# A change to a kernel

A Trainium2 kernel in Tile. Each change is traced through the code before it is run; then its result is given, and at the end why.

## The inputs

From the reference program:

~~~python
kernel_name = 'mk_cond_resid_d2_seqx_r2_c85c95'
~~~

The reference program's inputs, by name, type and shape:

~~~text
x: float32 [8, 512, 512]
cond_1024: float32 [8, 512]
L0_cond_base_layer: float32 [512, 512]
L0_cond_w1: float32 [512, 512]
L0_cond_b1: float32 [512]
L0_cond_w2: float32 [512, 8192]
L0_cond_b2: float32 [8192]
L0_cond_ln_g: float32 [512]
L0_cond_ln_b: float32 [512]
L1_cond_router_W: float32 [1024, 8]
L1_cond_router_bias: float32 [8]
L1_cond_w1: float32 [512, 1024]
L1_cond_w3: float32 [512, 1024]
L1_cond_w2: float32 [1024, 512]
L1_cond_W1e: float32 [8, 512, 512]
L1_cond_W2e: float32 [8, 512, 512]
~~~

## The kernel

This version passes the check below.

~~~python
from contextlib import ExitStack
import concourse.bass as bass
import concourse.tile as tile
from concourse import mybir
from concourse.masks import make_identity
from concourse._compat import with_exitstack
F32 = mybir.dt.float32
F16 = mybir.dt.float16
I32 = mybir.dt.int32
U32 = mybir.dt.uint32
AF = mybir.ActivationFunctionType
ALU = mybir.AluOpType
AX = mybir.AxisListType
P = 128
D = 512
NB = 8
NT = 32
NE = 8
HS = 1024
RANK = 8
NSLOT = 71
NFULL = 64
WHERE = 8
NST = 5
PRE = (0, 5, 3, 4, 1)
POST = (2, 6, 7)
LN_EPS = 1e-5
SX = 16.0
SBASE = 16.0
SXA = 64.0
SH = 64.0
SW = 1024.0
SZ = 4.0
SG = 0.25
PASSES = ((0, 0), (0, 1), (1, 0))
@with_exitstack
def cond_resid_kernel(
    ctx: ExitStack,
    tc: tile.TileContext,
    x: bass.AP,
    cond: bass.AP,
    base_layer: bass.AP,
    c_w1: bass.AP,
    c_b1: bass.AP,
    c_w2: bass.AP,
    c_b2: bass.AP,
    ln_g: bass.AP,
    ln_b: bass.AP,
    router_W: bass.AP,
    router_bias: bass.AP,
    s_w1: bass.AP,
    s_w3: bass.AP,
    s_w2: bass.AP,
    W1e: bass.AP,
    W2e: bass.AP,
    out: bass.AP,
):
    nc = tc.nc
    PSUM = bass.MemoryType.PSUM
    xf = x.flatten_outer_dims()
    cst = ctx.enter_context(tc.tile_pool(name="cst", bufs=1, side="left"))
    big = ctx.enter_context(tc.tile_pool(name="big", bufs=1, side="left"))
    dram = ctx.enter_context(tc.tile_pool(name="dram", bufs=1, space=bass.MemoryType.DRAM))
    ps = ctx.enter_context(tc.tile_pool(name="ps", bufs=1, space=PSUM))
    x2d = dram.tile([NT * P, 2 * D], F16, name="x2d")
    bd = dram.tile([NB * 4 * P, D], F32, name="bd")
    yd = dram.tile([NSLOT * P, D], F32, name="yd")
    def bank(tag, bufs, name, shape=(P, 512), dtype=F32):
        return ps.tile(list(shape), dtype, tag=tag, bufs=bufs, name=name)
    def split(hi, lo, src, scale, lo_engine=None):
        nc.scalar.activation(hi, src, AF.Copy, scale=scale)
        (lo_engine or nc.vector).scalar_tensor_tensor(lo, src, scale, hi, op0=ALU.mult, op1=ALU.subtract)
    identF = cst.tile([P, P], F32, name="identF")
    make_identity(nc, identF)
    bias8 = cst.tile([P, NE], F32, name="bias8")
    s_all = cst.tile([P, NT, NE], F32, name="s_all")
    r16 = cst.tile([P, 4, 16], F16, name="r16")
    tb = cst.tile([P, NB, NE], F32, name="tb")
    sl = cst.tile([P, 2, NT], U32, name="sl")
    gate = cst.tile([P, 2, NT], F32, name="gate")
    ids = cst.tile([P, NSLOT], U32, name="ids")
    eidx = cst.tile([1, NSLOT + 1], I32, name="eidx")
    xt = big.tile([P, NB, 4, 2, 4, P], F16, name="xt")
    ws1 = big.tile([P, 2, 4, HS], F16, name="ws1")
    ws3 = big.tile([P, 2, 4, HS], F16, name="ws3")
    ws2 = big.tile([P, 2, 8, D], F16, name="ws2")
    wk = ctx.enter_context(tc.tile_pool(name="wk", bufs=1, side="left", reuse_waits="tile"))
    w2e = xt.rearrange("p e t h c m -> p e (t h c m)").rearrange("p e (h c o) -> p e h c o", h=2, c=4)
    room = [w[:, h].rearrange("p c n -> p (c n)")[:, k * 2048 : (k + 1) * 2048] for w in (ws1, ws3) for h in range(2) for k in range(2)]
    w2st, w2hl = room[:NST], [v.rearrange("p (h w) -> p h w", h=2) for v in room[NST:]]
    w2st = [v.bitcast(F32) for v in w2st]
    ws2v = ws2.rearrange("p a f o -> p (a f o)")
    xbp = ws2v[:, 0 : NB * 4 * P].rearrange("p (b c m) -> p b c m", b=NB, c=4)
    y0a = ws2v[:, 4096:8192].bitcast(F32).rearrange("p (t o) -> p t o", t=4)
    def transposed(dst, src):
        nc.sync.dma_start_transpose(dst, src)
    def stile(tag, bufs, name, shape=(P, D), dtype=F32):
        return wk.tile(list(shape), dtype, tag=tag, bufs=bufs, name=name)
    def shared_blocks(blocks):
        prev = None
        def second(lo, hi):
            b, f, a, py, _ = prev
            for t in range(lo, hi):
                for i, (ha, hw) in enumerate(PASSES):
                    nc.tensor.matmul(
                        py[t],
                        a[:, ha, t * P : (t + 1) * P],
                        ws2[:, hw, f, :],
                        start=(f == 0 and i == 0),
                        stop=(f == 7 and i == 2),
                    )
        def finished():
            b, f, _, py, finish = prev
            if f == 7:
                for t in range(4):
                    finish(b, t, py[t])
        py = None
        for b, xsrc, finish in blocks:
            for f in range(8):
                pp = []
                for i, w in enumerate((ws1, ws3)):
                    pp.append(bank(("p1", "p3")[i], 1, f"pp{b}_{f}_{i}"))
                    n = 0
                    for c in range(4):
                        for hw, hx in PASSES:
                            nc.tensor.matmul(
                                pp[i],
                                w[:, hw, c, f * P : (f + 1) * P],
                                xsrc[:, :, hx, c, :],
                                start=(n == 0),
                                stop=(n == 11),
                            )
                            n += 1
                    yield b, f, i
                s = stile("s", 2, f"s{b}_{f}")
                nc.scalar.activation(s, pp[0], AF.Silu, scale=1.0 / SW)
                mark["dve"] = nc.vector.tensor_tensor(s, pp[1], s, op=ALU.mult)
                a = stile("aT", 2, f"a{b}_{f}", (P, 2, D), F16)
                split(a[:, 0, :], a[:, 1, :], s, SG / SW)
                if prev is not None:
                    second(0, 2)
                    yield b, f, 2
                    second(2, 4)
                    finished()
                    yield b, f, 3
                if f == 0:
                    py = [bank("py", 4, f"py{b}_{t}") for t in range(4)]
                prev = (b, f, a, py, finish)
        yield None
        second(0, 4)
        finished()
    mark = {}
    KS = 1.0 / (SG * SW * 3.0)
    spot = cst.tile([P, 1], F32, name="spot")
    def warm_table(func):
        nc.scalar.activation(spot, identF[:, 0:1], func)
    rest = {}
    def preload(b, t):
        if t < 4 and b != PRE[-1]:
            rest[b, t] = wtile("xg", 3, f"rest{b}_{t}", (P, 2 * D), F16)
            r0 = b * 512 + t * P
            nc.sync.dma_start(rest[b, t], x2d[r0 : r0 + P, :])
    def finish_pre(b, t, py):
        r0 = b * 512 + t * P
        acc = stile("fx", 3, f"facc{b}_{t}")
        if b == PRE[-1]:
            if t % 2:
                nc.scalar.activation(acc, py, AF.Copy, scale=KS)
            else:
                nc.vector.tensor_scalar_mul(acc, py, KS)
        else:
            xh = rest.pop((b, t))
            nc.vector.scalar_tensor_tensor(acc, py, KS, xh[:, 0:D], op0=ALU.mult, op1=ALU.add)
            nc.vector.tensor_tensor(acc, acc, xh[:, D : 2 * D], op=ALU.add)
            preload(b, t + 2)
        nc.sync.dma_start(bd[r0 : r0 + P, :], acc)
    with ExitStack() as c12:
        p12 = c12.enter_context(tc.tile_pool(name="p12", bufs=1, side="right", reuse_waits="tile"))
        identH = p12.tile([P, P], F16, name="identH")
        nc.vector.tensor_copy(identH, identF)
        y0r = p12.tile([P, 2, 4, D], F32, name="y0r")
        def y0_of(b, t):
            if b == 0:
                return y0a[:, t, :]
            if b < 3:
                return y0r[:, b - 1, t, :]
            return early(b + 3)[:, t, :]
        b1sb = p12.tile([P, 4], F32, name="b1sb")
        rwsb = p12.tile([P, 8, NE], F32, name="rwsb")
        b2sb = p12.tile([P, 2, 4, RANK], F32, name="b2sb")
        bw = p12.tile([P, 2, 4, D], F16, name="bw")
        def early(b):
            v = xt[:, b].rearrange("p t h c m -> p (t h c m)").bitcast(F32)
            return v.rearrange("p (c o) -> p c o", c=4)
        def base_weights(c):
            st = early(5)[:, c, :]
            nc.sync.dma_start(st, base_layer[c * P : (c + 1) * P, :])
            d = st[:, c * P : (c + 1) * P]
            nc.vector.scalar_tensor_tensor(d, identF, 2.0, d, op0=ALU.mult, op1=ALU.add)
            split(bw[:, 0, c, :], bw[:, 1, c, :], st, SBASE)
        def x_load(b, h):
            xs = p12.tile([P, 2, D], F32, tag="stg", bufs=4, name=f"xs{b}_{h}")
            r0 = b * 512 + h * 256
            nc.sync.dma_start(xs, xf[r0 : r0 + 256, :].rearrange("(t p) c -> p t c", p=P))
            return xs
        def x_turn(b, t, xs):
            pt = bank(("tr", "rs")[t % 2], 1, f"xp{b}_{t}", (P, 4, P))
            for c in range(4):
                nc.tensor.transpose(pt[:, c, :], xs[:, c * P : (c + 1) * P], identF)
            split(xt[:, b, t, 0], xt[:, b, t, 1], pt, SX)
        def x_block(b):
            for h in range(2):
                xs = x_load(b, h)
                for i in range(2):
                    x_turn(b, 2 * h + i, xs[:, i, :])
        def base_mm(po, b, t, stop):
            n = 0
            for c in range(4):
                for hx, hb in PASSES:
                    nc.tensor.matmul(
                        po,
                        xt[:, b, t, hx, c, :],
                        bw[:, hb, c, :],
                        start=(n == 0),
                        stop=(stop and n == 11),
                    )
                    n += 1
        def base_block(b):
            for t in range(4):
                po = bank(("p1", "p3")[t % 2], 1, f"pb{b}_{t}")
                base_mm(po, b, t, True)
                nc.scalar.activation(y0_of(b, t), po, AF.Copy, scale=1.0 / (SX * SBASE))
        ones8 = p12.tile([NB, P], F32, name="ones8")
        nc.vector.memset(ones8, 1.0)
        opening = c12.enter_context(ExitStack())
        opening.enter_context(
            tc.manual_schedule(engines={mybir.EngineType.DVE, mybir.EngineType.Activation})
        )
        cond_sb = p12.tile([NB, D], F32, tag="x2", bufs=2, name="cond_sb")
        gb = w2hl[-1][:NB].rearrange("p h w -> p (h w)").bitcast(F32).rearrange("p (a d) -> p a d", a=2)
        warm_table(AF.Sqrt)
        for t in range(4):
            xs = p12.tile([P, D], F32, tag="stg", bufs=4, name=f"xs0_{t}")
            nc.sync.dma_start(xs, xf[t * P : (t + 1) * P, :])
            base_weights(t)
            if t == 0:
                nc.sync.dma_start(cond_sb, cond)
                nc.sync.dma_start(gb[:, 0, :], ln_g[None, :].to_broadcast([NB, D]))
                nc.sync.dma_start(gb[:, 1, :], ln_b[None, :].to_broadcast([NB, D]))
            x_turn(0, t, xs)
            if t == 2:
                cT = p12.tile([P, 2, 4, NB], F32, name="cT")
                pct = bank("py", 4, "pct", (P, 2, 4, NB))
                for i, src in enumerate((ae, cond_sb)):
                    for c in range(4):
                        nc.tensor.transpose(pct[:, i, c, :], src[:, c * P : (c + 1) * P], identF[:NB, :NB])
                nc.vector.tensor_copy(cT, pct)
            if t == 1:
                stats = p12.tile([NB, 6], F32, name="stats")
                nc.vector.bn_stats(stats, cond_sb)
                mv = p12.tile([NB, 2], F32, name="mv")
                nc.vector.bn_aggr(mv, stats)
                ve = p12.tile([NB, 1], F32, name="ve")
                nc.vector.tensor_scalar_add(ve, mv[:, 1:2], LN_EPS)
                rec = p12.tile([NB, 1], F32, name="rec")
                nc.vector.reciprocal(rec, ve)
                rs0 = p12.tile([NB, 1], F32, name="rs0")
                nc.scalar.activation(rs0, rec, AF.Sqrt)
                warm_table(AF.Gelu)
                tn = p12.tile([NB, 1], F32, name="tn")
                nc.vector.tensor_mul(tn, rs0, rs0)
                nc.vector.tensor_mul(tn, tn, ve)
                nc.vector.tensor_scalar(tn, tn, -0.5, 1.5, op0=ALU.mult, op1=ALU.add)
                rs = p12.tile([NB, 1], F32, name="rs")
                nc.vector.tensor_mul(rs, rs0, tn)
                ae = p12.tile([NB, D], F32, tag="x2", bufs=2, name="ae")
                nc.vector.tensor_scalar(ae, cond_sb, mv[:, 0:1], rs, op0=ALU.subtract, op1=ALU.mult)
                nc.vector.tensor_mul(ae, ae, gb[:, 0, :])
                nc.vector.tensor_add(ae, ae, gb[:, 1, :])
        w1st = early(7)
        for h in range(2):
            nc.sync.dma_start(
                w1st[:, 2 * h : 2 * h + 2, :],
                c_w1[h * 256 : (h + 1) * 256, :].rearrange("(c p) j -> p c j", p=P),
            )
        with nc.allow_non_contiguous_dma(reason="small vectors"):
            nc.sync.dma_start(b1sb, c_b1.rearrange("(c p) -> p c", p=P))
        pht = bank("py", 4, "pht", (P, 4, NB))
        for j in range(4):
            for c in range(4):
                nc.tensor.matmul(
                    pht[:, j, :],
                    w1st[:, c, j * P : (j + 1) * P],
                    cT[:, 0, c, :],
                    start=(c == 0),
                    stop=(c == 3),
                )
        hF = p12.tile([P, 4, NB], F32, name="hF")
        opening.close()
        for j in range(4):
            nc.scalar.activation(hF[:, j, :], pht[:, j, :], AF.Gelu, bias=b1sb[:, j : j + 1])
        h16 = p12.tile([P, 4, 16], F16, name="h16")
        split(h16[:, :, 0:8], h16[:, :, 8:16], hF, SH)
        x_block(1)
        with nc.allow_non_contiguous_dma(reason="small vectors"):
            nc.sync.dma_start(rwsb, router_W.rearrange("(c p) e -> p c e", p=P))
            nc.sync.dma_start(b2sb, c_b2.rearrange("(a c p r) -> p a c r", a=2, p=P, r=RANK))
        nc.sync.dma_start(bias8, router_bias[None, :].to_broadcast([P, NE]))
        split(r16[:, :, 0:8], r16[:, :, 8:16], rwsb[:, 0:4, :], SW)
        ptl = bank("py", 4, "ptl", (NB, NE))
        for c in range(4):
            nc.tensor.matmul(
                ptl, cT[:, 1, c, :], rwsb[:, 4 + c, :], start=(c == 0), stop=(c == 3)
            )
        tl = p12.tile([NB, NE], F32, name="tl")
        nc.vector.tensor_copy(tl, ptl)
        tld = p12.tile([NB, NB, NE], F32, name="tld")
        nc.vector.tensor_tensor(
            tld,
            tl[:, None, :].to_broadcast([NB, NB, NE]),
            identF[:NB, :NB, None].to_broadcast([NB, NB, NE]),
            op=ALU.mult,
        )
        ptb = bank("py", 4, "ptb", (P, NB, NE))
        nc.tensor.matmul(ptb, ones8, tld, start=True, stop=True)
        nc.vector.tensor_copy(tb, ptb)
        pxw = [bank("py", 4, f"pxw{a}", (P, 4, RANK, 16)) for a in range(2)]
        xab = [p12.tile([P, 4 * RANK, NB], F32, tag="sz", bufs=6, name=f"xab{a}") for a in range(2)]
        xap = p12.tile([P, NB, 4, 64], F16, name="xap")
        nc.gpsimd.memset(xap.rearrange("p b c m -> p (b c m)").bitcast(F32), 0.0)
        nc.gpsimd.memset(xbp.rearrange("p b c m -> p (b c m)").bitcast(F32), 0.0)
        zero = xbp.rearrange("p b c m -> p (b c m)").bitcast(F32).rearrange("p (n o) -> p n o", o=D)
        for i in range(NFULL, NSLOT, 4):
            n = min(4, NSLOT - i)
            nc.sync.dma_start(
                yd[i * P : (i + n) * P, :].rearrange("(n p) o -> p n o", p=P), zero[:, :n, :]
            )
        xbt = p12.tile([P, NB, D], F16, name="xbt")
        def w2_piece(n):
            a, ch, kc = n // 16, (n // 4) % 4, n % 4
            st, wh = w2st[n % NST], w2hl[n % (8 - NST)]
            c0 = a * 4096 + ch * 1024
            nc.sync.dma_start(st, c_w2[kc * P : (kc + 1) * P, c0 : c0 + 1024])
            split(wh[:, 0, :], wh[:, 1, :], st, SW)
            for r in range(RANK):
                for hw in range(2):
                    nc.tensor.matmul(
                        pxw[a][:, ch, r, :],
                        wh[:, hw, :].rearrange("p (d r) -> p r d", r=RANK)[:, r, :],
                        h16[:, kc, :],
                        start=(ch == 0 and kc == 0 and r == 0 and hw == 0),
                        stop=(ch == 3 and kc == 3 and r == RANK - 1 and hw == 1),
                        skip_group_check=True,
                    )
        def w2_end(a):
            xr = p12.tile([P, 4 * RANK, NB], F32, tag="x2", bufs=2, name=f"xr{a}")
            nc.vector.tensor_reduce(
                xr, pxw[a].rearrange("p c r (h b) -> p (c r) b h", h=2), AX.X, ALU.add
            )
            nc.vector.scalar_tensor_tensor(
                xab[a],
                xr,
                1.0 / (SH * SW),
                b2sb[:, a].rearrange("p c r -> p (c r)")[:, :, None].to_broadcast([P, 4 * RANK, NB]),
                op0=ALU.mult,
                op1=ALU.add,
            )
            v = xab[a].rearrange("p (c r) b -> p b c r", c=4)
            dst = (xap, xbp)[a]
            hi = dst[:, :, :, 0:8]
            nc.scalar.activation(hi, v, AF.Copy, scale=SXA)
            lo = dst[:, :, :, 8:16] if a == 0 else dst[:, :, :, 16:24]
            for c in range(4):
                nc.vector.scalar_tensor_tensor(
                    lo[:, :, c], v[:, :, c], SXA, hi[:, :, c], op0=ALU.mult, op1=ALU.subtract
                )
            if a == 0:
                for g in (16, 32):
                    nc.vector.tensor_copy(dst[:, :, :, g : g + 16], dst[:, :, :, 0:16])
            else:
                for g in (8, 32, 40):
                    nc.vector.tensor_copy(dst[:, :, :, g : g + 8], hi)
                nc.vector.tensor_copy(dst[:, :, :, 24:32], lo)
                nc.vector.tensor_copy(dst[:, :, :, 64:128], dst[:, :, :, 0:64])
                for b in range(NB):
                    pt = bank(("tr", "rs")[b % 2], 1, f"xbtp{b}", (P, 4, P), F16)
                    for c in range(4):
                        nc.tensor.transpose(pt[:, c, :], xbp[:, b, c, :], identH)
                    nc.vector.tensor_copy(xbt[:, b, :], pt.rearrange("p c o -> p (c o)"))
        szs = {}
        def lowrank_z(b, tag="py", bufs=4):
            pz = bank(tag, bufs, f"pz{b}")
            for c in range(4):
                for hx in range(2):
                    nc.tensor.matmul(
                        pz[64 * hx : 64 * hx + 64, :],
                        xap[:, b, c, :],
                        xt[:, b, :, hx, c, :],
                        start=(c == 0),
                        stop=(c == 3),
                    )
            szs[b] = sz = p12.tile([P, 512], F16, tag="sz", bufs=6, name=f"sz{b}")
            k = SZ / (SX * SXA)
            nc.scalar.activation(sz, pz, AF.Copy, scale=k)
            for lo in (32, 96):
                v = slice(lo, lo + 32)
                nc.vector.scalar_tensor_tensor(
                    sz[v, :], pz[v, :], k, sz[v, :], op0=ALU.mult, op1=ALU.subtract
                )
        for b in range(5):
            if b:
                x_block(b + 1)
            for n in range(8 * b - 1 if b else 0, 8 * b + 7):
                if n < 32:
                    w2_piece(n)
                    if n == 15:
                        w2_end(0)
                    if n == 31:
                        w2_end(1)
            base_block(b)
        lowrank_z(0)
        lowrank_z(5)
        def x2_tile(b, t, fused, tag="tr", po=None):
            if po is None:
                po = bank(tag, 1, f"pl{b}_{t}")
                if fused:
                    base_mm(po, b, t, False)
            nc.tensor.matmul(po, szs[b][:, t * P : (t + 1) * P], xbt[:, b, :], start=not fused, stop=True)
            xh = p12.tile([P, 2, D], F16, tag="x2h", bufs=3, name=f"x2h{b}_{t}")
            if fused:
                split(xh[:, 0, :], xh[:, 1, :], po, 1.0 / (SX * SBASE))
            else:
                x2 = p12.tile([P, D], F32, tag="x2", bufs=2, name=f"x2_{b}_{t}")
                nc.vector.scalar_tensor_tensor(
                    x2, po, 1.0 / (SZ * SXA), y0_of(b, t), op0=ALU.mult, op1=ALU.add
                )
                split(xh[:, 0, :], xh[:, 1, :], x2, 1.0)
            r0 = b * 512 + t * P
            xh = xh.rearrange("p h c -> p (h c)")
            transposed(xt[:, b, t].rearrange("p h c m -> p (h c) m"), xh)
            nc.sync.dma_start(x2d[r0 : r0 + P, :], xh)
        def scores(b, t):
            for c in range(4):
                for hx in range(2):
                    nc.tensor.matmul(
                        prt[:, b, t, :],
                        xt[:, b, t, hx, c, :],
                        r16[:, c, :],
                        start=(c == 0 and hx == 0),
                        stop=(c == 3 and hx == 1),
                    )
            if t == 3:
                lg = s_all[:, 4 * b : 4 * b + 4, :]
                nc.vector.tensor_reduce(
                    lg, prt[:, b].rearrange("p t (h e) -> p t e h", h=2), AX.X, ALU.add
                )
                nc.vector.scalar_tensor_tensor(
                    lg,
                    lg,
                    1.0 / SW,
                    tb[:, b : b + 1, :].to_broadcast([P, 4, NE]),
                    op0=ALU.mult,
                    op1=ALU.add,
                )
        def x_late(b, t):
            xs = p12.tile([P, D], F32, tag="stg", bufs=4, name=f"xs{b}_{t}")
            r0 = b * 512 + t * P
            nc.sync.dma_start(xs, xf[r0 : r0 + P, :])
            xh = p12.tile([P, 2, D], F16, tag="x2h", bufs=3, name=f"xh{b}_{t}")
            split(xh[:, 0, :], xh[:, 1, :], xs, SX)
            transposed(
                xt[:, b, t].rearrange("p h c m -> p (h c) m"), xh.rearrange("p h c -> p (h c)")
            )
        def load_shared(n):
            st = p12.tile([P, 1024], F32, tag="stg", bufs=4, name=f"wst{n}")
            if n < 8:
                w, dst, c = (s_w1, ws1, n) if n < 4 else (s_w3, ws3, n - 4)
                nc.sync.dma_start(st, w[c * P : (c + 1) * P, :])
                split(dst[:, 0, c, :], dst[:, 1, c, :], st, SW)
            else:
                f = 2 * (n - 8)
                sv = st.rearrange("p (f o) -> p f o", f=2)
                nc.sync.dma_start(
                    sv, s_w2[f * P : (f + 2) * P, :].rearrange("(f p) o -> p f o", p=P)
                )
                split(ws2[:, 0, f : f + 2, :], ws2[:, 1, f : f + 2, :], sv, SW)
        pls = [bank("py", 4, f"pl5_{t}") for t in range(2)]
        for t in range(2):
            base_mm(pls[t], 5, t, False)
        ctx.enter_context(tc.manual_schedule(engines={mybir.EngineType.PE}))
        for t in range(4):
            x2_tile(0, t, False, ("tr", "rs", "p1", "p3")[t])
        for n in range(12):
            load_shared(n)
        pls += [bank("py", 4, f"pl5_{t}") for t in range(2, 4)]
        for t in range(2, 4):
            base_mm(pls[t], 5, t, False)
        for t in range(4):
            x2_tile(5, t, True, po=pls[t])
        for b, tag in ((3, "tr"), (4, "rs"), (1, "p3"), (2, "tr")):
            lowrank_z(b, tag, 1)
        prt = bank("rs", 1, "prt", (P, NB, 4, 16))
        steps = []
        for b, fused in ((3, False), (4, False), (1, False), (2, False), (6, True), (7, True)):
            if fused:
                steps.append((lowrank_z, b, "tr", 1))
            steps += [(x2_tile, b, t, fused) for t in range(4)]
        late = [(x_late, b, t) for b in (6, 7) for t in range(4)]
        waiting = [(b, t) for b in (0, 5) for t in range(4)]
        fresh = []
        flow = shared_blocks([(b, xt[:, b], finish_pre) for b in PRE])
        for b, f, place in flow:
            if place == 0 and f > 0 or (f, place) == (0, 1) or f == 7:
                for w in waiting:
                    scores(*w)
                waiting, fresh = fresh, []
            if steps:
                step, *args = steps.pop(0)
                step(*args)
                if step is x2_tile:
                    fresh.append(args[:2])
            if len(steps) <= 17 and late:
                step, *args = late.pop(0)
                step(*args)
            if (f, place) == (7, 3):
                break
        for w in waiting + fresh:
            scores(*w)
    p3 = ctx.enter_context(tc.tile_pool(name="p3", bufs=1, side="right", reuse_waits="tile"))
    w1t = p3.tile([P, NE, 2, 4, D], F16, name="w1t")
    w1v = w1t.rearrange("p e h c o -> p e (h c o)")
    def wtile(tag, bufs, name, shape=(P, D), dtype=F32):
        return p3.tile(list(shape), dtype, tag=tag, bufs=bufs, name=name)
    def dispatch():
        spare = w1v[:, 6:8].rearrange("p e n -> p (e n)")
        A, B = (
            spare[:, n : n + 1024].bitcast(F32).rearrange("p (a n) -> p a n", a=2)
            for n in (5120, 6144)
        )
        C = spare[:, 7168:8192].rearrange("p (a n) -> p a n", a=4)
        made = [0]
        def scratch(n, dtype, c=w1v[:, 3]):
            k = n * (1 if dtype == F16 else 2)
            made[0] += k
            v = c[:, made[0] - k : made[0]]
            return v if dtype == F16 else v.bitcast(dtype)
        iotaI, tokI = scratch(P, I32), scratch(NT, I32)
        iotaF, tokF, iotaH = scratch(P, F32), scratch(NT, F32), scratch(P, F16)
        ones, tri = scratch(P, F16), scratch(P, F16)
        idf = scratch(2 * NT, F32).rearrange("p (t k) -> p t k", k=2)
        d8 = scratch(6 * NE, F32).rearrange("p (i e) -> p i e", e=NE)
        n8 = scratch(NE, I32)
        nc.gpsimd.iota(iotaI, pattern=[[1, P]], base=0, channel_multiplier=0)
        nc.gpsimd.iota(tokI, pattern=[[P, NT]], base=-2048, channel_multiplier=1)
        nc.vector.tensor_copy(iotaF, iotaI)
        nc.vector.tensor_copy(iotaH, iotaI)
        nc.vector.tensor_copy(tokF, tokI)
        nc.vector.memset(ones, 1.0)
        nc.gpsimd.affine_select(
            out=tri,
            in_=ones,
            compare_op=ALU.is_gt,
            fill=0.0,
            base=0,
            pattern=[[1, P]],
            channel_multiplier=-1,
        )
        cn, sc = A[:, 0, :], A[:, 1, :]
        slm, tmp = B[:, 0, :], B[:, 1, :]
        nc.scalar.activation(s_all, s_all, AF.Sigmoid)
        sel = A[:, 0, :].rearrange("p (t e) -> p t e", e=NE)
        nc.vector.tensor_tensor(
            sel, s_all, bias8[:, None, :].to_broadcast([P, NT, NE]), op=ALU.add
        )
        mx = A[:, 1, :].rearrange("p (t e) -> p t e", e=NE)
        ix = B[:, 0, :].rearrange("p (t e) -> p t e", e=NE).bitcast(U32)
        for t in range(NT):
            nc.vector.max(mx[:, t, :], sel[:, t, :])
            nc.vector.max_index(ix[:, t, :], mx[:, t, :], sel[:, t, :])
            if t % 8 == 7:
                yield
        nc.vector.tensor_copy(idf, ix[:, :, 0:2])
        te = lambda a: a.rearrange("p (t e) -> p t e", e=NE)
        et = lambda a: a.rearrange("p (e t) -> p e t", t=NT)
        for k in range(2):
            nc.vector.tensor_tensor(
                te(C[:, k, :]),
                iotaF[:, None, 0:NE].to_broadcast([P, NT, NE]),
                idf[:, :, k : k + 1].to_broadcast([P, NT, NE]),
                op=ALU.is_equal,
            )
        nc.vector.tensor_add(C[:, 2, :], C[:, 0, :], C[:, 1, :])
        for _ in range(4):
            yield
        pd = bank("tr", 1, "pd", (P, 2, 256))
        nc.tensor.matmul(pd[:, 0, :], tri, C[:, 2, :], start=True, stop=True)
        nc.tensor.matmul(pd[:, 1, :], ones, C[:, 2, :], start=True, stop=True)
        nc.vector.tensor_copy(et(cn), te(pd[:, 1, :]).rearrange("p t e -> p e t"))
        nc.vector.tensor_tensor_scan(sc, cn, cn, 0.0, op0=ALU.add, op1=ALU.max)
        yield
        send, ne, nt, tinc, adj = (d8[:, i, :] for i in range(5))
        nc.vector.tensor_copy(send, et(sc)[:, :, NT - 1])
        nc.vector.tensor_copy(ne[:, 0:1], send[:, 0:1])
        nc.vector.tensor_tensor(ne[:, 1:], send[:, 1:], send[:, : NE - 1], op=ALU.subtract)
        nc.vector.tensor_scalar_add(n8, ne, 127.0)
        nc.vector.tensor_single_scalar(n8, n8, 7, op=ALU.logical_shift_right)
        nc.vector.tensor_copy(nt, n8)
        nc.vector.tensor_tensor_scan(tinc, nt, nt, 0.0, op0=ALU.add, op1=ALU.max)
        nc.vector.tensor_tensor(adj, tinc, nt, op=ALU.subtract)
        nc.vector.scalar_tensor_tensor(adj, adj, 128.0, ne, op0=ALU.mult, op1=ALU.add)
        nc.vector.tensor_tensor(adj, adj, send, op=ALU.subtract)
        yield
        nc.vector.tensor_tensor(sc, sc, cn, op=ALU.subtract)
        nc.vector.tensor_tensor(
            et(sc), et(sc), adj[:, :, None].to_broadcast([P, NE, NT]), op=ALU.add
        )
        nc.vector.tensor_tensor(
            te(slm), te(pd[:, 0, :]), et(sc).rearrange("p e t -> p t e"), op=ALU.add
        )
        yield
        E = A.rearrange("p a (n k t) -> p (a n) k t", k=2, t=NT)
        slf, sk = E[:, 0], E[:, 1]
        qrf, den = E[:, 2:4], E[:, 4:6].rearrange("p a b t -> p (a b) t")
        qr = E[:, 6:8].bitcast(U32)
        for k in range(2):
            nc.vector.tensor_tensor(tmp, slm, C[:, k, :], op=ALU.mult)
            nc.vector.tensor_reduce(slf[:, k, :], te(tmp), AX.X, ALU.add)
        yield
        nc.vector.tensor_copy(sl, slf)
        nc.vector.tensor_single_scalar(qr[:, 0], sl, 7, op=ALU.logical_shift_right)
        nc.vector.tensor_single_scalar(qr[:, 1], sl, 127, op=ALU.bitwise_and)
        nc.vector.tensor_copy(qrf, qr)
        cmp = (
            B[0:1].rearrange("p a b -> p (a b)").bitcast(F16)[:, : NSLOT * NE]
        ).rearrange("p (j e) -> p j e", e=NE)
        nc.vector.tensor_tensor(
            cmp,
            iotaF[0:1, 0:NSLOT, None].to_broadcast([1, NSLOT, NE]),
            tinc[0:1, None, :].to_broadcast([1, NSLOT, NE]),
            op=ALU.is_ge,
        )
        ef = C[0:1, 3, :].bitcast(F32)[:, :NSLOT]
        nc.vector.tensor_reduce(ef, cmp, AX.X, ALU.add)
        nc.vector.tensor_scalar_min(eidx[:, :NSLOT], ef, float(NE - 1))
        nc.vector.tensor_copy(eidx[:, NSLOT:], tinc[0:1, NE - 1 : NE])
        yield
        rt = w1v[:, 4:6].rearrange("p e (n m) -> p (e n) m", m=P)
        qt = spare[:, : 2 * NT * NSLOT]
        qt = qt.rearrange("p (n j) -> p n j", j=NSLOT)
        H = NT // 4
        for k in range(2):
            for i in range(4):
                n0, ts = k * NT + i * H, slice(i * H, (i + 1) * H)
                nc.vector.tensor_tensor(
                    rt[:, n0 : n0 + H],
                    iotaH[:, None, :].to_broadcast([P, H, P]),
                    qrf[:, 1, k, ts, None].to_broadcast([P, H, P]),
                    op=ALU.is_equal,
                )
                yield
                q = qt[:, n0 : n0 + H]
                nc.vector.tensor_tensor(
                    q,
                    iotaH[:, None, :NSLOT].to_broadcast([P, H, NSLOT]),
                    qrf[:, 0, k, ts, None].to_broadcast([P, H, NSLOT]),
                    op=ALU.is_equal,
                )
                nc.vector.tensor_tensor(
                    q, q, tokF[:, ts, None].to_broadcast([P, H, NSLOT]), op=ALU.mult
                )
                yield
        for k in range(2):
            nc.vector.tensor_tensor(
                tmp, s_all.rearrange("p t e -> p (t e)"), C[:, k, :], op=ALU.mult
            )
            nc.vector.tensor_reduce(sk[:, k, :], te(tmp), AX.X, ALU.add)
        yield
        nc.vector.tensor_add(den[:, 0], sk[:, 0], sk[:, 1])
        nc.vector.tensor_scalar_add(den[:, 1], den[:, 0], 1e-9)
        nc.vector.reciprocal(den[:, 2], den[:, 1])
        nc.vector.tensor_single_scalar(den[:, 1], den[:, 0], 1e-9, op=ALU.is_gt)
        nc.vector.tensor_scalar(den[:, 3], den[:, 1], -0.5, 0.5, op0=ALU.mult, op1=ALU.add)
        nc.vector.tensor_mul(den[:, 2], den[:, 2], den[:, 1])
        for k in range(2):
            nc.vector.tensor_mul(gate[:, k, :], sk[:, k, :], den[:, 2])
            nc.vector.tensor_add(gate[:, k, :], gate[:, k, :], den[:, 3])
        nc.vector.tensor_scalar_mul(gate, gate, 1.0 / 3.0)
        for _ in range(6):
            yield
        pa = bank("tr", 1, "pa", (P, NSLOT))
        for n in range(2 * NT):
            nc.tensor.matmul(pa, rt[:, n], qt[:, n], start=(n == 0), stop=(n == 2 * NT - 1))
        nc.vector.tensor_scalar_add(ids, pa, 2048.0)
    def load_expert(src, dst, e, c):
        st = wtile("hT", 4, f"est{e}_{c}")
        nc.sync.dma_start(st, src[e, c * P : (c + 1) * P, :])
        split(dst[:, e, 0, c, :], dst[:, e, 1, c, :], st, SW)
    xgs, xts = {}, {}
    def gather(xg, j):
        nc.gpsimd.indirect_dma_start(
            out=xg,
            out_offset=None,
            in_=x2d,
            in_offset=bass.IndirectOffsetOnAxis(ap=ids[:, j : j + 1], axis=0),
        )
    def ex_gather(j):
        xgs[j] = wtile("xg", 3, f"xg{j}", (P, 2 * D), F16)
        gather(xgs[j], j)
    def ex_turn(j, xT):
        xts[j] = xT
        transposed(xT.rearrange("p h c m -> p (h c) m"), xgs.pop(j))
    sort = dispatch()
    loads = [(W1e, w1t, e, c) for e in range(3) for c in range(4)]
    loads += [(W2e, w2e, e, c) for e in POST for c in range(4)]
    tail = [(W1e, w1t, e, c) for e in range(3, NE) for c in range(4)]
    preload(PRE[0], 0)
    preload(PRE[0], 1)
    for at in flow:
        if at is None:
            break
        b, f, place = at
        if (b, f, place) == (PRE[-1], 7, 2):
            warm_table(AF.Gelu)
        if (b, f, place) == (PRE[-1], 6, 3):
            for j in range(2):
                ex_gather(j)
            ex_turn(0, wtile("hT", 4, "xgt0", (P, 2, 4, P), F16))
        if (f, place) == (7, 0):
            for t in range(2):
                preload(b, t)
        if next(sort, 0) == 0:
            loads += tail
            tail = []
        if f == 1 and place == 0 and b != PRE[0]:
            done = PRE[PRE.index(b) - 1]
            loads += [(W2e, w2e, done, c) for c in range(4)]
        if place in (1, 3) and loads:
            load_expert(*loads.pop(0))
    assert not tail
    loads += [(W2e, w2e, PRE[-1], c) for c in range(4)]
    while loads:
        load_expert(*loads.pop(0))
    def ex_mm(po, lhs, w, ev):
        n = 0
        for c in range(4):
            for hx, hw in PASSES:
                nc.tensor.matmul(
                    po,
                    lhs[:, hx, c, :],
                    w[:, bass.ds(ev, 1), hw, c, :].rearrange("p a o -> p (a o)"),
                    start=(n == 0),
                    stop=(n == 11),
                )
                n += 1
    LAG = 2
    hts, evs = {}, {}
    def ex_up(j, po, xT, g, hh, hT):
        evs[j] = nc.tensor.value_load(eidx[0:1, j : j + 1], min_val=0, max_val=NE - 1)
        ex_mm(po, xT, w1t, evs[j])
        nc.scalar.activation(g, po, AF.Gelu, scale=1.0 / SW)
        split(hh[:, 0, :], hh[:, 1, :], g, 1.0)
        transposed(hT.rearrange("p h c m -> p (h c) m"), hh.rearrange("p h c -> p (h c)"))
    def ex_down(i, po, hT, y):
        ex_mm(po, hT, w2e, evs.pop(i))
        nc.scalar.activation(y, po, AF.Copy, scale=1.0 / SW)
        nc.sync.dma_start(yd[i * P : (i + 1) * P, :], y)
    def ex_first(j):
        ph = bank(("p1", "p3")[j % 2], 1, f"ph{j}")
        g = stile("s", 2, f"g{j}")
        hh = stile("fx", 3, f"hh{j}", (P, 2, D), F16)
        hts[j] = wtile("hT", 4, f"ht{j}", (P, 2, 4, P), F16)
        ex_up(j, ph, xts.pop(j), g, hh, hts[j])
    def ex_second(i):
        po = bank("py", 4, f"pe{i}")
        ex_down(i, po, hts.pop(i), stile("s", 2, f"y{i}"))
    def ex_x(j):
        ex_turn(j, stile("aT", 2, f"xgt{j}", (P, 2, 4, P), F16))
    more = nc.values_load(eidx[0:1, NSLOT : NSLOT + 1], min_val=NFULL, max_val=NSLOT)
    def ex_more():
        xg = wtile("xg", 3, "xgm", (P, 2 * D), F16)
        xT = stile("aT", 2, "xtm", (P, 2, 4, P), F16)
        hT = [wtile("hT", 4, f"htm{i}", (P, 2, 4, P), F16) for i in range(2)]
        g = stile("s", 2, "gm")
        hh = stile("fx", 3, "hhm", (P, 2, D), F16)
        y = stile("fx", 3, "ym")
        ph = [bank(t, 1, f"ph{t}m") for t in ("p1", "p3")]
        po = bank("py", 4, "pom")
        def some(lo, hi):
            for j in range(lo, hi + 1):
                if j < hi:
                    gather(xg, j)
                    transposed(xT.rearrange("p h c m -> p (h c) m"), xg)
                    ex_up(j, ph[j % 2], xT, g, hh, hT[j % 2])
                if j > lo:
                    ex_down(j - 1, po, hT[(j - 1) % 2], y)
        with tc.If(more > NFULL):
            some(NFULL, NFULL + 2)
            with tc.If(more > NFULL + 2):
                some(NFULL + 2, NSLOT)
    with tc.manual_schedule(engines={mybir.EngineType.Pool}):
        for j in range(NFULL + LAG):
            if j == WHERE:
                ex_more()
            if j + 2 < NFULL:
                ex_gather(j + 2)
            if j + 1 < NFULL:
                ex_x(j + 1)
            if j < NFULL:
                ex_first(j)
            if j == 0:
                for _ in flow:
                    pass
            if j == NFULL - 1:
                warm_table(AF.Silu)
            if j >= LAG:
                ex_second(j - LAG)
    np_ = len(POST)
    rows = w1v[:, np_:].rearrange("p e n -> p (e n)").bitcast(F32).rearrange(
        "p (n o) -> p n o", o=D
    )
    nrow = [0]
    def row():
        nrow[0] += 1
        return rows[:, 4 + (nrow[0] - 1) % (4 * (NE - np_) - 4), :]
    def fetch(n):
        ys = []
        if n // 4 in POST:
            acc = rows[:, n % 4, :]
        else:
            acc = row()
            nc.sync.dma_start(acc, bd[n * P : (n + 1) * P, :])
        if n // 4 in POST + PRE[-1:]:
            xh = row().bitcast(F16)
            nc.sync.dma_start(xh, x2d[n * P : (n + 1) * P, :])
            if n // 4 in POST:
                nc.gpsimd.tensor_tensor(acc, xh[:, 0:D], xh[:, D : 2 * D], op=ALU.add)
            else:
                nc.gpsimd.tensor_tensor(acc, acc, xh[:, 0:D], op=ALU.add)
                nc.gpsimd.tensor_tensor(acc, acc, xh[:, D : 2 * D], op=ALU.add)
        for k in range(2):
            y = row()
            nc.gpsimd.indirect_dma_start(
                out=y,
                out_offset=None,
                in_=yd,
                in_offset=bass.IndirectOffsetOnAxis(ap=sl[:, k, n : n + 1], axis=0),
            )
            ys.append(y)
        return n, acc, ys
    def add_experts(n, acc, ys):
        with tc.issue_after(mark["dve"].ins):
            for k in range(2):
                nc.vector.scalar_tensor_tensor(
                    acc, ys[k], gate[:, k, n : n + 1], acc, op0=ALU.mult, op1=ALU.add
                )
    def result(n, acc):
        nc.sync.dma_start(out[n * P : (n + 1) * P, :], acc)
    accs = {}
    def finish_post(b, t, py):
        n = b * 4 + t
        acc = accs.pop(n)
        nc.vector.scalar_tensor_tensor(acc, py, KS, acc, op0=ALU.mult, op1=ALU.add)
        result(n, acc)
    for i, b in enumerate(POST):
        for t in range(4):
            r0 = b * 512 + t * P
            transposed(
                w1v[:, i, t * 1024 : (t + 1) * 1024].rearrange("p (i m) -> p i m", m=P),
                x2d[r0 : r0 + P, :],
            )
    pre = [4 * b + t for b in PRE for t in range(4)]
    queue = pre[:6] + [4 * POST[0] + t for t in range(4)] + pre[6:14]
    queue += [4 * POST[1] + t for t in range(4)] + pre[14:]
    queue += [4 * POST[2] + t for t in range(4)]
    turned = [w1v[:, i].rearrange("p (t h c m) -> p t h c m", t=4, h=2, c=4) for i in range(3)]
    fetched = []
    places = 0
    for at in shared_blocks([(b, turned[i], finish_post) for i, b in enumerate(POST)]):
        if at is None:
            continue
        places += 1
        if places % 2 == 0 and queue and (len(queue) > 4 or places > 68):
            fetched.append(fetch(queue.pop(0)))
        if places % 2 == 1 and (len(fetched) > 3 or fetched and not queue):
            n, acc, ys = fetched.pop(0)
            add_experts(n, acc, ys)
            if n // 4 in POST:
                accs[n] = acc
            else:
                result(n, acc)
    assert not queue and not fetched
_INS = [
    "x",
    "cond_1024",
    "L0_cond_base_layer",
    "L0_cond_w1",
    "L0_cond_b1",
    "L0_cond_w2",
    "L0_cond_b2",
    "L0_cond_ln_g",
    "L0_cond_ln_b",
    "L1_cond_router_W",
    "L1_cond_router_bias",
    "L1_cond_w1",
    "L1_cond_w3",
    "L1_cond_w2",
    "L1_cond_W1e",
    "L1_cond_W2e",
]
_OUTS = [((NT * P, D), "float32")]
def kernel(**inputs):
    import numpy as _np
    import concourse.bacc as _bacc
    import concourse.tile as _tile
    from concourse import mybir as _mybir
    from concourse.bass_utils import run_bass_kernel_spmd as _run
    nc = _bacc.Bacc("TRN2", target_bir_lowering=False, num_devices=1)
    arrays, args = {}, []
    for name in _INS:
        a = _np.ascontiguousarray(inputs[name])
        arrays[f"in_{name}_dram"] = a
        args.append(
            nc.dram_tensor(
                f"in_{name}_dram", a.shape, _mybir.dt.from_np(a.dtype), kind="ExternalInput"
            ).ap()
        )
    for i, (shape, dtype) in enumerate(_OUTS):
        dt = _mybir.dt.from_np(_np.dtype(dtype))
        args.append(nc.dram_tensor(f"out_{i}_dram", shape, dt, kind="ExternalOutput").ap())
    with _tile.TileContext(nc) as tc:
        cond_resid_kernel(tc, *args)
    r = _run(nc, [arrays], core_ids=[0])
    return r.results[0]["out_0_dram"].reshape(NB, NT * P // NB, D)
~~~

## The check

Each version is built for the chip and then run in the instruction-level simulator with its race detector on. The run must end, and the outputs must be finite and agree with the reference within bounds. A version can fail by a data race, a semaphore race, a deadlock, NaN or inf, wrong values, a read of memory that it has not written, or a refusal by the build. The simulator fills memory that was never written with NaN and refuses most reads of bytes that still belong to an earlier tile. Tile gives a tile its slot at its first write; tiles of one tag take their slots in the order in which the code first writes them, while other ready work may be reordered; a deadlock over slots is found when the kernel is built.

## Change 1, to the kernel above

~~~diff
--- before.py
+++ after.py
@@ -325,7 +325,7 @@
         nc.tensor.matmul(ptb, ones8, tld, start=True, stop=True)
         nc.vector.tensor_copy(tb, ptb)
         pxw = [bank("py", 4, f"pxw{a}", (P, 4, RANK, 16)) for a in range(2)]
-        xab = [p12.tile([P, 4 * RANK, NB], F32, tag="sz", bufs=6, name=f"xab{a}") for a in range(2)]
+        xab = [p12.tile([P, NB, 4 * RANK], F32, tag="sz", bufs=6, name=f"xab{a}") for a in range(2)]
         xap = p12.tile([P, NB, 4, 64], F16, name="xap")
         nc.gpsimd.memset(xap.rearrange("p b c m -> p (b c m)").bitcast(F32), 0.0)
         nc.gpsimd.memset(xbp.rearrange("p b c m -> p (b c m)").bitcast(F32), 0.0)
@@ -358,35 +358,36 @@
                 xr, pxw[a].rearrange("p c r (h b) -> p (c r) b h", h=2), AX.X, ALU.add
             )
             nc.vector.scalar_tensor_tensor(
-                xab[a],
+                xab[a].rearrange("p b m -> p m b"),
                 xr,
                 1.0 / (SH * SW),
                 b2sb[:, a].rearrange("p c r -> p (c r)")[:, :, None].to_broadcast([P, 4 * RANK, NB]),
                 op0=ALU.mult,
                 op1=ALU.add,
             )
-            v = xab[a].rearrange("p (c r) b -> p b c r", c=4)
-            dst = (xap, xbp)[a]
-            hi = dst[:, :, :, 0:8]
-            nc.scalar.activation(hi, v, AF.Copy, scale=SXA)
-            lo = dst[:, :, :, 8:16] if a == 0 else dst[:, :, :, 16:24]
+        def parts(a, dst, bs, lo):
+            v = xab[a][:, bs].rearrange("p b (c r) -> p (b c) r", c=4)
+            d = dst[:, bs].rearrange("p b c m -> p (b c) m")
+            nc.scalar.activation(d[:, :, 0:8], v, AF.Copy, scale=SXA)
+            nc.vector.scalar_tensor_tensor(
+                d[:, :, lo : lo + 8], v, SXA, d[:, :, 0:8], op0=ALU.mult, op1=ALU.subtract
+            )
+            return d
+        def xa_parts():
+            d = parts(0, xap, slice(0, NB), 8)
+            for g in (16, 32):
+                nc.vector.tensor_copy(d[:, :, g : g + 16], d[:, :, 0:16])
+        def xb_parts(bs):
+            d = parts(1, xbp, bs, 16)
+            nc.vector.tensor_copy(d[:, :, 8:16], d[:, :, 0:8])
+            nc.vector.tensor_copy(d[:, :, 24:32], d[:, :, 16:24])
+            nc.vector.tensor_copy(d[:, :, 32:48], d[:, :, 0:16])
+            nc.vector.tensor_copy(d[:, :, 64:112], d[:, :, 0:48])
+        def xb_turn(b, tag):
+            pt = bank(tag, 1, f"xbtp{b}", (P, 4, P), F16)
             for c in range(4):
-                nc.vector.scalar_tensor_tensor(
-                    lo[:, :, c], v[:, :, c], SXA, hi[:, :, c], op0=ALU.mult, op1=ALU.subtract
-                )
-            if a == 0:
-                for g in (16, 32):
-                    nc.vector.tensor_copy(dst[:, :, :, g : g + 16], dst[:, :, :, 0:16])
-            else:
-                for g in (8, 32, 40):
-                    nc.vector.tensor_copy(dst[:, :, :, g : g + 8], hi)
-                nc.vector.tensor_copy(dst[:, :, :, 24:32], lo)
-                nc.vector.tensor_copy(dst[:, :, :, 64:128], dst[:, :, :, 0:64])
-                for b in range(NB):
-                    pt = bank(("tr", "rs")[b % 2], 1, f"xbtp{b}", (P, 4, P), F16)
-                    for c in range(4):
-                        nc.tensor.transpose(pt[:, c, :], xbp[:, b, c, :], identH)
-                    nc.vector.tensor_copy(xbt[:, b, :], pt.rearrange("p c o -> p (c o)"))
+                nc.tensor.transpose(pt[:, c, :], xbp[:, b, c, :], identH)
+            nc.vector.tensor_copy(xbt[:, b, :], pt.rearrange("p c o -> p (c o)"))
         szs = {}
         def lowrank_z(b, tag="py", bufs=4):
             pz = bank(tag, bufs, f"pz{b}")
@@ -415,8 +416,7 @@
                     w2_piece(n)
                     if n == 15:
                         w2_end(0)
-                    if n == 31:
-                        w2_end(1)
+                        xa_parts()
             base_block(b)
         lowrank_z(0)
         lowrank_z(5)
@@ -484,27 +484,46 @@
                     sv, s_w2[f * P : (f + 2) * P, :].rearrange("(f p) o -> p f o", p=P)
                 )
                 split(ws2[:, 0, f : f + 2, :], ws2[:, 1, f : f + 2, :], sv, SW)
-        pls = [bank("py", 4, f"pl5_{t}") for t in range(2)]
-        for t in range(2):
+        def base5(t):
+            pls.append(bank("py", 4, f"pl5_{t}"))
             base_mm(pls[t], 5, t, False)
+        pls = []
         ctx.enter_context(tc.manual_schedule(engines={mybir.EngineType.PE}))
-        for t in range(4):
-            x2_tile(0, t, False, ("tr", "rs", "p1", "p3")[t])
-        for n in range(12):
-            load_shared(n)
-        pls += [bank("py", 4, f"pl5_{t}") for t in range(2, 4)]
-        for t in range(2, 4):
-            base_mm(pls[t], 5, t, False)
-        for t in range(4):
-            x2_tile(5, t, True, po=pls[t])
-        for b, tag in ((3, "tr"), (4, "rs"), (1, "p3"), (2, "tr")):
-            lowrank_z(b, tag, 1)
+        with tc.manual_schedule(
+            engines={mybir.EngineType.DVE, mybir.EngineType.Activation}
+        ):
+            w2_end(1)
+            xb_parts(slice(0, 1))
+            load_shared(0)
+            base5(0)
+            xb_turn(0, "tr")
+            xb_parts(slice(1, NB))
+            for t in range(4):
+                x2_tile(0, t, False, ("tr", "rs", "p1", "p3")[t])
+            base5(1)
+            load_shared(1)
+            load_shared(2)
+            load_shared(3)
+            for i, b in enumerate((5, 3, 4, 1, 2, 6, 7)):
+                xb_turn(b, ("tr", "rs")[i % 2])
+            base5(2)
+            load_shared(4)
+            load_shared(5)
+            base5(3)
+            load_shared(6)
+            load_shared(7)
+            load_shared(8)
+            for t in range(4):
+                x2_tile(5, t, True, po=pls[t])
+            for b, tag in ((3, "tr"), (4, "rs"), (1, "p1"), (2, "tr")):
+                lowrank_z(b, tag, 1)
         prt = bank("rs", 1, "prt", (P, NB, 4, 16))
         steps = []
         for b, fused in ((3, False), (4, False), (1, False), (2, False), (6, True), (7, True)):
             if fused:
                 steps.append((lowrank_z, b, "tr", 1))
             steps += [(x2_tile, b, t, fused) for t in range(4)]
+        pieces = list(range(9, 12))
         late = [(x_late, b, t) for b in (6, 7) for t in range(4)]
         waiting = [(b, t) for b in (0, 5) for t in range(4)]
         fresh = []
@@ -514,6 +533,8 @@
                 for w in waiting:
                     scores(*w)
                 waiting, fresh = fresh, []
+            if pieces:
+                load_shared(pieces.pop(0))
             if steps:
                 step, *args = steps.pop(0)
                 step(*args)
~~~

### Trace

1. The hunks in order.
 - `xab` becomes `[P, NB, 4 * RANK]`; the tag is still "sz", bufs 6.
 - `w2_end` keeps only the reduce and a transposed write of `xab[a]`. New `parts`, `xa_parts`, `xb_parts` and `xb_turn` fill `xap`, `xbp` and `xbt`.
 - In the block loop `xa_parts()` follows `w2_end(0)`, and `w2_end(1)` leaves the loop.
 - `base5` allocates the `pl5_t` banks one at a time. A section with DVE and Activation in manual order reorders `w2_end(1)`, the turns, `x2_tile(0)`, `load_shared(0..8)`, `x2_tile(5)` and four `lowrank_z` calls, one of them moved from "p3" to "p1".
 - `pieces` carries `load_shared(9..11)` into the flow loop.

2. The new layout of `xab`. The output is `xab[a].rearrange("p b m -> p m b")`, so it is [P, 32, 8], the same as `xr` and the broadcast of `b2sb`. All 256 F32 elements are written. `v = xab[a][:, bs].rearrange("p b (c r) -> p (b c) r", c=4)`: the step of b is 32, that of c is 8 and r is 1, so (b c) merges to a step of 8. For b=1, c=2, r=3 the offset is 32+16+3=51, which is m=19 of block 1, and m=19 is c=2, r=3 in `xr`. Values agree. Size per partition is 8*32*4 = 1024 B, as before and as `sz` (512*2). Every operand has at most three dims in SBUF and is F32 or F16, legal for VectorE and ScalarE.

3. Is `xap` the same as before? In `d`, hi goes to 0:8, lo to 8:16, then 0:16 is copied to 16:32 and 32:48. Columns 48:64 keep the `gpsimd.memset` zeros. The old code made exactly this. It is written right after n=15, before `lowrank_z(0)` reads it.

4. Is `xbp` the same? Old: hi at 0:8, 8:16, 32:40, 40:48; lo at 16:24 and 24:32; 48:64 zero; then 64:128 repeats 0:64. New: 0:8 hi, 16:24 lo, 8:16 from 0:8, 24:32 from 16:24, 32:48 from 0:16 (hi, hi), 64:112 from 0:48. Columns 112:128 are not copied now; the memset left them zero, and the old copy put the zeros of 48:64 there. No copy overlaps its own source, so the split-port read of VectorE's 2-port modes does no harm. `slice(0, 1)` and `slice(1, NB)` together cover all 8 blocks.

5. `xbp` shares bytes with `ws2`: `ws2v[:, 0:4096]` is `ws2[:, 0]`, and `y0a` is `ws2[:, 1]`. `load_shared(8)` writes f=0,1 of both halves, that is blocks b=0,1 of `xbp` (512 F16 each) and `y0a[:, 0]`. Could it come before a reader? The turns are 0, then `(5, 3, 4, 1, 2, 6, 7)`, eight in all, and every `x2_tile(0, t)` is traced; both stand before `load_shared(8)`. All are views of one tile, so Tile orders write after read. The DMAs that read `zero` from `xbp` were traced before `xb_parts` writes it.

6. Could moving pieces 9 to 11 leave `ws2` unloaded when read? The flow yields (f0,0), (f0,1), (f1,0) first, and `pieces.pop(0)` loads n=9, 10, 11 there, which are f = 2-3, 4-5, 6-7. `second` for f=0 runs within f=1 after place 1, reading only what `load_shared(8)` wrote. f=2 is read at f=3. Writes precede reads in code. `ws1` and `ws3` need n=0..7, all in the manual section, which stands before the flow; n=0..7 overwrite `room`, whose last reader is `w2_piece(31)`, earlier in code.

7. Slots of "sz". The order of first writes changes: xab0, sz0, sz5, xab1, sz3, sz4 fill six. sz1 takes the slot of xab0, last read in `xa_parts`. sz2 needs one of sz0, sz5, xab1: the last reads of all three stand earlier (`x2_tile(0)`, `x2_tile(5)`, `xb_parts`). sz6 and sz7 come in the flow, after more of these have ended. No cycle.

8. Slots of "py", four banks. `pxw[1]` now lives across `lowrank_z(0)` and `lowrank_z(5)`. Live then: pxw1, pz0, pz5, three of four, since pxw0 ended at `w2_end(0)`. `pl5_0` takes the fourth. `pl5_1` needs pxw1, pz0 or pz5, whose last readers are the reduce in `w2_end(1)` and the `sz` instructions, all earlier in code. `pl5_2` and `pl5_3` get the other two. With four `pl5` live, nothing in "py" is asked for until `py{b}_{t}` in the flow, after `x2_tile(5, t)`. Closed.

9. The single banks in the section. "tr": xbtp0, pl0_0, xbtp5, xbtp4, xbtp2, xbtp7, pz3, pz2. "rs": pl0_1, xbtp3, xbtp1, xbtp6, pz4, then `prt`. "p1": pl0_2, pz1, then the flow's `pp`. "p3": pl0_3, then `pp`. Each user is drained by DVE or ACT instructions that stand before the next user's first matmul. Eight banks in total are unchanged.

10. Can the fixed order of PE, DVE and ACT lock? The order is the trace order, so a wait can only be bad if it needs a later instruction on a fixed queue. `xb_turn(0)` on PE needs `xb_parts(slice(0, 1))`, earlier; its copy to `xbt[:, 0, :]` precedes `x2_tile(0, ...)`. `x2` (bufs 2) starts with xr1, last read in `w2_end(1)`. `x2h` (bufs 3) frees by SP DMAs that depend only on the earlier split. `stg` (bufs 4) gets `wst` loads whose predecessors are split before them. Nesting under the PE schedule has a counterpart in the Pool section inside it. No backward wait is found.

11. The accumulation groups. `base5` opens with `start` on its own bank and `x2_tile(5, ...)` continues with `start=False`. The Trainium skill's PSUM page says that a first matmul's flag clears bits over its own bank; the F16 transposes between, which clear their bank's bits, write "tr" and "rs", not "py". `pl5_t` keeps its bits.

12. Names and data for the remaining tiles. `szs[5]` and `xbt[:, 5, :]` exist before `x2_tile(5)`; blocks 3, 4, 1, 2, 6, 7 are turned before the flow. `pls` is bound before `base5` is called. y0 of blocks 3 and 4 sits in `xt[:, 6]` and `xt[:, 7]`; `x_late` starts only at `len(steps) <= 17`, after nine pops from 26, past all eight tiles of blocks 3 and 4.

13. No fault was found. The riskiest new access is `load_shared(8)` overwriting `xbp` and `y0a` within `ws2`; `xb_turn(0, "tr")`, `x2_tile(0, t)` and `for i, b in enumerate((5, 3, 4, 1, 2, 6, 7))` ahead of it close it. What remains is a slot order under the fixed queues that the scheduler sees otherwise. The forecast is a pass.

Verdict before the run: it passes the check (chance of passing: 88 in 100).

### Result

The version passed the check.

## Why change 1 passed

A near version read memory that it had not written, or went out of bounds:

~~~text
RuntimeError: Attempt to read data for sbuf tensor s_all_75 (id: 8) accessed memory that's partially uninitialized
~~~

From that version to this one:

~~~diff
--- before.py
+++ after.py
@@ -516,14 +516,13 @@
             for t in range(4):
                 x2_tile(5, t, True, po=pls[t])
-            for b, tag in ((3, "tr"), (4, "rs")):
+            for b, tag in ((3, "tr"), (4, "rs"), (1, "p1"), (2, "tr")):
                 lowrank_z(b, tag, 1)
         prt = bank("rs", 1, "prt", (P, NB, 4, 16))
         steps = []
         for b, fused in ((3, False), (4, False), (1, False), (2, False), (6, True), (7, True)):
-            if b not in (3, 4):
+            if fused:
                 steps.append((lowrank_z, b, "tr", 1))
             steps += [(x2_tile, b, t, fused) for t in range(4)]
-        for n in range(9, 12):
-            steps.insert(2 * (n - 9), (load_shared, n))
+        pieces = list(range(9, 12))
         late = [(x_late, b, t) for b in (6, 7) for t in range(4)]
         waiting = [(b, t) for b in (0, 5) for t in range(4)]
@@ -535,4 +534,6 @@
                     scores(*w)
                 waiting, fresh = fresh, []
+            if pieces:
+                load_shared(pieces.pop(0))
             if steps:
                 step, *args = steps.pop(0)
~~~

The easiest place to break is the drain of `steps`. Each trip of the first flow loop pops one step, and the loop ends at `if (f, place) == (7, 3): break`. In the first block f=0 yields twice, since `prev` is still None, and f=1 to 7 yield four times each: 30 trips. Here `steps` holds 24 `x2_tile` entries and two `lowrank_z` entries, 26, so it empties with four trips spare. `pieces` drains beside it, one per trip, and takes none of its places.

The near version put `lowrank_z` for 1, 2, 6 and 7 and the three `load_shared` calls into `steps`: 24 + 4 + 3 = 31. Thirty pops leave `x2_tile(7, 3)` unrun, so `fresh` never holds (7, 3), `scores(7, 3)` is never issued, and its `t == 3` branch never writes `s_all[:, 28:32, :]`. The message names `s_all_75` as "partially uninitialized". The reader is likely `nc.scalar.activation(s_all, s_all, AF.Sigmoid)`. The two hunks shown bring the list back to 26.

The deciding rule is in the code: nothing runs what remains in `steps` after the break, and no assert checks it. The simulator's refusal to read memory that was never written only exposes it. A chip run of the near version was not run.

The trace in hindsight. The forecast was right. Every step's conclusion holds, but step 10 gives two false reasons. The `x2h` slots do not wait on the split alone, since `transposed` writes `xt[:, b, t]` and so also waits for the earlier matmuls that read it. The `stg` tiles just before the first `wst` loads are `xs4_*` and `xs5_*`, which `nc.tensor.transpose` reads, not a split. Those readers all stand earlier in the code. The pass agrees with steps 5 and 6 (`ws2` overwritten only after its `xbp` and `y0a` readers, and loaded before `second`) and with 7 to 10, where the build found no slot deadlock. The trace never compared the length of `steps` with the number of yields. Step 12 has "nine pops from 26" and step 6 runs the first three trips, but neither counts the 30 trips up to (7, 3), the margin that the near version overran by one. Step 13 therefore names `load_shared(8)` as the riskiest access and leaves the drain unexamined. Step 10 closes on "No backward wait is found" without following each wait; the pass settles that for this build.

To carry over. Where a change moves work into or out of a list that a loop pops once per trip, count the entries against the trips before the break, and check whether anything runs or asserts the remainder.
